# A change to a kernel

A Trainium2 kernel in Tile. Each change is traced through the code before it is run; then its result is given, and at the end why.

## The inputs

From the reference program:

~~~python
kernel_name = 'mk_perceiver_d1_seqx_r2_7116a6'
~~~

The reference program's inputs, by name, type and shape:

~~~text
x: float32 [1, 512, 512]
ctx_1024: float32 [1, 8192, 512]
L0_xattn_gamma_x: float32 [512]
L0_xattn_beta_x: float32 [512]
L0_xattn_gamma_l: float32 [512]
L0_xattn_beta_l: float32 [512]
L0_xattn_Wq: float32 [512, 512]
L0_xattn_Wkv: float32 [512, 1024]
L0_xattn_Wo: float32 [512, 512]
L0_attn_Wq: float32 [8, 512, 512]
L0_attn_bq: float32 [8, 512]
L0_attn_Wk: float32 [8, 512, 512]
L0_attn_bk: float32 [8, 512]
L0_attn_Wv: float32 [8, 512, 512]
L0_attn_bv: float32 [8, 512]
L0_attn_Wo: float32 [8, 512, 512]
L0_attn_bo: float32 [8, 512]
L0_attn_ln1_s: float32 [8, 512]
L0_attn_ln1_b: float32 [8, 512]
L0_attn_Wf1: float32 [8, 512, 2048]
L0_attn_bf1: float32 [8, 2048]
L0_attn_Wf2: float32 [8, 2048, 512]
L0_attn_bf2: float32 [8, 512]
L0_attn_ln2_s: float32 [8, 512]
L0_attn_ln2_b: float32 [8, 512]
L0_ffn_controller: float32 [512, 16, 4]
L0_ffn_f1: float32 [512, 16, 4, 64]
L0_ffn_f2: float32 [16, 4, 64, 512]
L0_ffn_bias: float32 [16, 4, 64]
~~~

## The kernel

This version passes the check below.

~~~python
from contextlib import ExitStack, nullcontext
import concourse.bass as bass
import concourse.tile as tile
from concourse import mybir
from concourse._compat import with_exitstack
from concourse.masks import make_identity
F32 = mybir.dt.float32
I32 = mybir.dt.int32
AF = mybir.ActivationFunctionType
ALU = mybir.AluOpType
AX = mybir.AxisListType
PSUM = bass.MemoryType.PSUM
DRAM = bass.MemoryType.DRAM
P = 128
D = 512
DC = D // P
T = 512
TT = T // P
CTX = 8192
BLK = 512
NBLK = CTX // BLK
SPT = 4
NT = NBLK // SPT
NCHUNK = (CTX + T) // P
HD = 64
NPAIR = 4
NL = 8
DFF = 2048
NF = DFF // P
GS = 16
NG = T // GS
NES = 64
SCALE = HD**-0.5
C_GX, C_BX, C_GL, C_BL = 0, 4, 8, 12
C_BQ, C_BK, C_BV = 16, 48, 80
C_BF1 = 112
C_EB = C_BF1 + NL * NF
C_S1, C_B1, C_S2, C_B2 = (C_EB + NES // 2 + i * NL * DC for i in range(4))
NCOL = C_B2 + NL * DC
R_BO, R_S1, R_B1, R_BF2, R_S2, R_B2 = range(6)
K_MASK, K_GM, K_TIE, K_PICK = 0, 512, 520, 536
NSQ = NES * (P // GS) // P
NC = K_PICK
NK = NC + NSQ * P
@with_exitstack
def perceiver_kernel(
    ctx: ExitStack, tc: tile.TileContext, x, cx, wq_x, wkv_x, wo_x, wq, wk, wv, wo, wf1, wf2,
    ctrl, f1, f2, cols, rows, consts, trig, out,
):
    nc = tc.nc
    def pool(name, bufs, space=None, stack=ctx, **kw):
        if space is not None:
            kw["space"] = space
        return stack.enter_context(tc.tile_pool(name=name, bufs=bufs, **kw))
    cpool = pool("const", 1)
    res = pool("res", 1)
    small = pool("small", 4)
    BIGW = DC * 512
    def big_tile(p, name):
        return p.tile([P, BIGW], F32, tag="big", name=name)
    ident = cpool.tile([P, P], F32, name="ident")
    make_identity(nc, ident)
    x_sb = res.tile([P, TT, D], F32, name="x_sb")
    col = cpool.tile([P, NCOL], F32, name="col")
    def stt(eng, out, a, c, b, op0, op1):
        if eng is nc.vector:
            return eng.scalar_tensor_tensor(out, a, c, b, op0, op1)
        eng.tensor_scalar(out, a, c, None, op0)
        return eng.tensor_tensor(out, out, b, op1)
    latest = [None]
    def rsqrt_of(var, n, eps, eng=nc.vector):
        ve = small.tile([P, n], F32, tag=f"ve{n}", name="ve")
        eng.tensor_scalar(ve, var, eps, None, ALU.add)
        vh = small.tile([P, n], F32, tag=f"vh{n}", name="vh")
        eng.tensor_scalar(vh, ve, -0.5, None, ALU.mult)
        yg = small.tile([P, n], I32, tag=f"yg{n}", name="yg")
        eng.tensor_scalar(yg, ve.bitcast(I32), -0.5, float(0x5F3759DF), ALU.mult, ALU.add)
        y = yg.bitcast(F32)
        for _ in range(3):
            t = small.tile([P, n], F32, tag=f"nt{n}", name="nt")
            if n == 1:
                stt(eng, t, y, y, vh, ALU.mult, ALU.mult)
            else:
                eng.tensor_tensor(t, y, y, ALU.mult)
                eng.tensor_tensor(t, t, vh, ALU.mult)
            y2 = small.tile([P, n], F32, tag=f"ny{n}", name="ny")
            latest[0] = stt(eng, y2, t, 1.5, y, ALU.add, ALU.mult)
            y = y2
        return y
    def moments(src, n):
        mv = small.tile([P, n, 2], F32, tag=f"mv{n}", name="mv")
        for i in range(n):
            st = small.tile([P, 6], F32, tag="st", name="st")
            nc.vector.bn_stats(st, src[:, i, :])
            nc.vector.bn_aggr(mv[:, i, :], st)
        return mv
    def normalize(dst, src, n, eps, roots=None):
        mv, r = roots or (moments(src, n), None)
        if r is None:
            r = rsqrt_of(mv[:, :, 1], n, eps)
        for i in range(n):
            last = nc.vector.tensor_scalar(
                dst[:, i, :], src[:, i, :], mv[:, i, 0:1], r[:, i : i + 1], ALU.subtract, ALU.mult
            )
        return last
    def weights(p, src, name, queue=nc.sync):
        w = big_tile(p, name)[:, : DC * 512].rearrange("p (c f) -> p c f", c=DC)
        queue.dma_start(out=w, in_=src.rearrange("(c p) f -> p c f", p=P))
        return w
    xa = ExitStack()
    wpool = pool("x_w", 1, stack=xa)
    tmp = pool("x_tmp", 1, stack=xa)
    xnp = pool("x_feat", 4, stack=xa)
    cbp = pool("x_rows", 4, stack=xa)
    xpool = pool("xattn", 1, stack=xa)
    kvp = pool("x_kv", 27, stack=xa)
    sp = pool("x_s", 18, stack=xa)
    ps_s = pool("ps_s", 5, PSUM, stack=xa)
    ps_m = pool("ps_m", 1, PSUM, stack=xa)
    ps_o = pool("ps_o", 1, PSUM, stack=xa)
    xa.enter_context(tc.manual_schedule(engines={nc.tensor.engine}))
    def rows_tile(name):
        return cbp.tile([P, D], F32, tag="rows", name=name)
    def kv_tile(name):
        return kvp.tile([P, BLK], F32, tag="kv", name=name)
    def bank(name, shape=None):
        return ps_s.tile(shape or [P, BLK], F32, tag="s", name=name)
    loaded = [None]
    def load_rows(tiles, src, engines=(nc.sync,)):
        for t, dst in enumerate(tiles):
            loaded[0] = engines[t % len(engines)].dma_start(out=dst, in_=src[t * P : (t + 1) * P, :])
    mvs, roots = {}, {}
    behind, copied, newest = [None, None], [None], [None, None]
    def queued(behind_of):
        return tc.issue_after(behind_of[0].ins) if behind_of[0] else nullcontext()
    def moments_of(b, t):
        if t == 0:
            mvs[b] = small.tile([P, TT, 2], F32, tag="mvx", name="mvx")
        st = small.tile([P, 6], F32, tag="st", name="st")
        with queued(behind):
            nc.vector.bn_stats(st, rows_of[b][t])
            nc.vector.bn_aggr(mvs[b][:, t, :], st)
    def roots_of(b):
        eng = nc.gpsimd if b > 2 else nc.vector
        with queued(behind):
            r = rsqrt_of(mvs[b][:, :, 1], TT, 1e-5, eng)
        n = small.tile([P, TT], F32, tag="nmr", name="nmr")
        stt(eng, n, mvs[b][:, :, 0], -1.0, r, ALU.mult, ALU.mult)
        roots[b] = r, n
    def centre(b, t):
        src = rows_of[b][t]
        r, n = roots[b]
        if b == 1 and t % 2:
            nc.vector.tensor_scalar(src, src, r[:, t : t + 1], n[:, t : t + 1], ALU.mult, ALU.add)
            return
        with queued(copied):
            nc.scalar.activation(src, src, AF.Identity, bias=n[:, t : t + 1], scale=r[:, t : t + 1])
    def normalizing(b):
        yield from ((1 + t // 2, moments_of, b, t) for t in range(TT))
        yield (3, roots_of, b)
        yield from ((6 + t // 2, centre, b, t) for t in range(TT))
    wkv = wpool.tile([P, 2, DC, D], F32, tag="wkv", name="wkv")
    ones = cpool.tile([P, HD], F32, name="ones")
    nc.gpsimd.memset(ones, 1.0)
    qT = xpool.tile([P, NPAIR, T], F32, tag="qT", name="qT")
    oT = [xpool.tile([P, 2, T], F32, tag=f"oT{p}", name=f"oT{p}") for p in range(2)]
    oT += [x_sb[:, 2 * i : 2 * i + 2, :] for i in range(2)]
    H2 = HD // 2
    k_sb, v_sb, xT, part, rows_of, trigs = {}, {}, {}, {}, {}, {}
    def transpose_rows(b, dc, gcol, bcol):
        tiles = rows_of[b]
        pt = bank("pt")
        for t in range(TT):
            nc.tensor.transpose(pt[:, t * P : (t + 1) * P], tiles[t][:, dc * P : (dc + 1) * P], ident)
        xT[b, dc] = xnp.tile([P, BLK], F32, tag="xn", name="xn")
        scale, shift = (col[:, c + dc : c + dc + 1] for c in (gcol, bcol))
        if b == 1 and dc % 2:
            nc.vector.tensor_scalar(xT[b, dc], pt, scale, shift, ALU.mult, ALU.add)
        else:
            nc.scalar.activation(xT[b, dc], pt, AF.Identity, bias=shift, scale=scale)
    def keys_of(b, j):
        pk = bank("pk")
        for dc in range(DC):
            nc.tensor.matmul(
                pk, wkv[:, 0, dc, j * P : (j + 1) * P], xT[b, dc], start=(dc == 0), stop=(dc == DC - 1)
            )
        half = j % 2
        if half == 0:
            for c in ("cos0", "sin0", "sin1", "cos1"):
                part[c] = tmp.tile([P, BLK], F32, tag=c, name=c)
        if b == 0:
            nc.scalar.copy(part["cos" + str(half)], pk)
        else:
            for i, c in enumerate(("cos", "sin")):
                nc.vector.tensor_tensor(part[c + str(half)], pk, trigs[b][:, i, :], ALU.mult)
        if half == 0:
            return
        lo, hi = part["cos0"], part["cos1"]
        if b:
            nc.gpsimd.tensor_tensor(lo, lo, part["sin1"], ALU.subtract)
            nc.gpsimd.tensor_tensor(hi, hi, part["sin0"], ALU.add)
        for p in (j - 1, j):
            k_sb[b, p] = kv_tile(f"k{b}_{p}")
            for h in range(2):
                src = slice((p % 2 * 2 + h) * H2, (p % 2 * 2 + h + 1) * H2)
                for i, half_of in enumerate((lo, hi)):
                    o = h * HD + i * H2
                    nc.sync.dma_start(out=k_sb[b, p][o : o + H2, :], in_=half_of[src, :])
    def values_of(b, t):
        pv = bank("pv")
        for dc in range(DC):
            nc.tensor.matmul(
                pv, xT[b, dc][:, t * P : (t + 1) * P], wkv[:, 1, dc, :], start=(dc == 0), stop=(dc == DC - 1)
            )
        for p in range(NPAIR):
            if t == 0:
                v_sb[b, p] = kv_tile(f"v{b}_{p}")
            nc.scalar.copy(v_sb[b, p][:, t * P : (t + 1) * P], pv[:, p * P : (p + 1) * P])
    wo_last, x_last = [], []
    def fetch_block(b):
        rows_of[b] = [rows_tile(f"cb{t}") for t in range(TT)]
        load_rows(
            rows_of[b], cx[(b - 1) * BLK : b * BLK, :], (nc.sync, nc.scalar) if b == 1 else (nc.sync,)
        )
        if b == 1:
            with tc.issue_after(loaded[0].ins):
                nc.scalar.dma_start(out=col, in_=cols)
            fetch_weights(0)
        trigs[b] = xpool.tile([P, 2, BLK], F32, tag="trig", name="tg", bufs=1)
        nc.sync.dma_start(out=trigs[b], in_=trig[:, b - 1])
    def normalize_block(b):
        for _, f, *a in normalizing(b):
            f(*a)
    def fetch_last():
        wo_last.extend(rows_tile(f"wo{p}") for p in range(NPAIR))
        load_rows(wo_last, wo_x)
    def fetch_weights(i):
        nc.sync.dma_start(out=wkv[:, i], in_=wkv_x[:, i * D : (i + 1) * D].rearrange("(c p) f -> p c f", p=P))
    fetch_block(1)
    rows_of[0] = [kv_tile(f"lat{t}") for t in range(TT)]
    load_rows(rows_of[0], x)
    fetch_weights(1)
    wqx = [kv_tile(f"wqx{c}") for c in range(DC)]
    load_rows(wqx, wq_x)
    normalize_block(1)
    for dc in range(DC):
        transpose_rows(1, dc, C_GX, C_BX)
    for j in range(DC):
        keys_of(1, j)
        if j == 1:
            for t in range(2):
                values_of(1, t)
    fetch_block(2)
    normalize_block(0)
    normalize_block(0)
    for t in range(2, TT):
        values_of(1, t)
    for dc in range(DC):
        transpose_rows(0, dc, C_GL, C_BL)
    for p in range(NPAIR):
        pk = bank("pq")
        for dc in range(DC):
            nc.tensor.matmul(
                pk, wqx[dc][:, p * P : (p + 1) * P], xT[0, dc], start=(dc == 0), stop=(dc == DC - 1)
            )
        nc.vector.tensor_scalar(qT[:, p, :], pk, SCALE, None, ALU.mult)
    for j in range(DC):
        keys_of(0, j)
        values_of(0, j)
    normalize_block(2)
    STEP = 3.25
    units, met, k = [], [0] * NPAIR, 0
    while min(met) < NCHUNK:
        p = k % NPAIR
        upto = min(NCHUNK, int(3 + STEP * k)) if k else 4
        if upto > met[p]:
            units.append((p, met[p], upto))
            met[p] = upto
        k += 1
    size = [c1 - c0 for p, c0, c1 in units]
    last_of = {p: max(u for u in range(len(units)) if units[u][0] == p) for p in range(NPAIR)}
    steps = [(u, i) for u, n in enumerate(size) for i in range(n)]
    end = [(sum(size[: u + 1]) - 1) // 2 for u in range(len(units))]
    todo = {}
    def at(s, f, *a):
        todo.setdefault(s, []).append((f, a))
    for b in range(2, NBLK + 1):
        begin, gap = 8 * (b - 2), 1 if b < NBLK else 2
        for dc in range(DC):
            if dc == 2 and b > 2:
                at(begin, values_of, b - 1, TT - 1)
            at(begin, transpose_rows, b, dc, C_GX, C_BX)
        at(begin, *((fetch_block, b + 1) if b < NBLK else (fetch_last,)))
        pieces = *((keys_of, j) for j in range(2)), (values_of, 0), *((keys_of, j) for j in (2, 3)), (values_of, 1), (values_of, 2)
        for j, (f, i) in enumerate(pieces, 1):
            at(begin + j * gap, f, b, i)
        for e, f, *a in normalizing(b + 1) if b < NBLK else ():
            at(begin + e, f, *a)
    at(begin + 8 * gap, values_of, NBLK, TT - 1)
    pieced = set(todo)
    scores, mx, mrow, alpha, mbc, es, po = {}, {}, {}, {}, {}, {}, {}
    def score(u, i):
        p, c0, c1 = units[u]
        b, o = divmod((c0 + i) * P, BLK)
        pc = [ps_s.tile([P, T], F32, tag="s", name="pc") for h in range(2)]
        for h in range(2):
            hs = slice(h * HD, (h + 1) * HD)
            nc.tensor.matmul(pc[h], k_sb[b, p][hs, o : o + P], qT[hs, p, :], start=True, stop=True)
        sc = scores[u, i] = sp.tile([P, 2, T], F32, tag="s", name="sc")
        for h in range(2):
            copied[0] = nc.scalar.copy(sc[:, h, :], pc[h])
            if i == 1:
                if h == 0:
                    mx[u] = xpool.tile([P, 2, T], F32, tag="mx", name="mx")
                behind[0] = nc.vector.tensor_tensor(mx[u][:, h, :], pc[h], scores[u, 0][:, h, :], ALU.max)
            elif i:
                behind[0] = nc.vector.tensor_tensor(mx[u][:, h, :], pc[h], mx[u][:, h, :], ALU.max)
    def maxima(u):
        p = units[u][0]
        new = small.tile([P, 2 * TT], F32, tag="mrow", name="mrow", bufs=8)
        for h in range(2):
            pt = bank("pmx", [P, TT, P])
            for qc in range(TT):
                nc.tensor.transpose(pt[:, qc, :], mx[u][:, h, qc * P : (qc + 1) * P], ident)
            hs = slice(h * TT, (h + 1) * TT)
            if p in mrow:
                nc.vector.tensor_reduce(pt[:, 0, :TT], pt, AX.X, ALU.max)
                newest[1] = nc.vector.tensor_tensor(new[:, hs], pt[:, 0, :TT], mrow[p][:, hs], ALU.max)
            else:
                nc.vector.tensor_reduce(new[:, hs], pt, AX.X, ALU.max)
        if p in mrow:
            a = alpha[u] = small.tile([P, 2 * TT], F32, tag="alpha", name="alpha", bufs=4)
            nc.gpsimd.tensor_tensor(a, mrow[p], new, ALU.subtract)
            nc.scalar.activation(a, a, AF.Exp)
        mrow[p] = new
    def maxima_rows(u):
        mbc[u] = ps_m.tile([P, 2, T], F32, tag="m", name="mbc")
        m = mrow[units[u][0]]
        for c in range(2 * TT):
            h, qc = divmod(c, TT)
            nc.tensor.transpose(
                mbc[u][:, h, qc * P : (qc + 1) * P], m[:, c : c + 1].to_broadcast([P, P]), ident
            )
    def shrink(u):
        p = units[u][0]
        pa = bank("pa")
        for qc in range(TT):
            for h in range(2):
                c = h * TT + qc
                nc.tensor.matmul(
                    pa[h * HD : (h + 1) * HD, qc * P : (qc + 1) * P],
                    alpha[u][:, c : c + 1].to_broadcast([P, HD]), ident,
                    start=True, stop=True,
                )
        nc.vector.tensor_tensor(
            oT[p], oT[p], pa.unsqueeze(1).to_broadcast([P, 2, T]), ALU.mult
        )
    def exponentials(u, i, late=False):
        sc = scores[u, i]
        with tc.issue_after((newest if late else behind)[1].ins):
            nc.vector.tensor_tensor(sc, sc, mbc[u], ALU.subtract)
        nc.scalar.activation(sc, sc, AF.Exp)
        if u in direct:
            return
        if i == 1:
            es[u] = (
                xpool.tile([P, 2, T], F32, tag="es", name="es") if u % 2 or units[u][2] < NCHUNK else
                xpool.tile([P, 2, BLK], F32, tag="trig", name="es", bufs=1)
            )
            nc.gpsimd.tensor_tensor(es[u], scores[u, 0], sc, ALU.add)
        elif i:
            nc.gpsimd.tensor_tensor(es[u], es[u], sc, ALU.add)
    def weigh(u, i):
        p, c0, c1 = units[u]
        b, t = divmod(c0 + i, TT)
        if i == 0:
            po[u] = bank("po") if u == len(size) - 2 else ps_o.tile([P, T], F32, tag="o", name="po")
            if u in direct:
                pds[u] = bank("pd")
        for h in range(2):
            nc.tensor.matmul(
                po[u][h * HD : (h + 1) * HD, :],
                v_sb[b, p][:, t * P + h * HD : t * P + (h + 1) * HD],
                scores[u, i][:, h, :], start=(i == 0), stop=(i == c1 - c0 - 1),
            )
        for h in range(2) if u in direct else ():
            nc.tensor.matmul(
                pds[u][h * HD : (h + 1) * HD, :], ones, scores[u, i][:, h, :],
                start=(i == 0), stop=(i == c1 - c0 - 1),
            )
        if i == c1 - c0 - 1:
            gather(oT[p][:, 0, :], po[u], u)
    outT, pds, recip, pcs = {}, {}, {}, []
    direct = {len(size) - 1}
    finals = sorted(range(NPAIR), key=lambda p: last_of[p])
    def project(ps, tiles):
        for t in tiles:
            if ps[0] == finals[0]:
                pcs.append(bank("pc") if t == TT - 1 else ps_s.tile([P, D], F32, tag="s", name="pc"))
            for p in ps:
                nc.tensor.matmul(
                    pcs[t], outT[p][:, t * P : (t + 1) * P], wo_last[p],
                    start=(p == finals[0]), stop=(p == finals[-1]),
                )
    def gather(dst, src, u):
        if u in alpha:
            nc.vector.tensor_tensor(dst, src, dst, ALU.add)
        else:
            nc.scalar.copy(dst, src)
    def sums(u):
        p = units[u][0]
        pd = pds[u] if u in direct else bank("pd")
        for h in range(2) if u not in direct else ():
            nc.tensor.matmul(pd[h * HD : (h + 1) * HD, :], ones, es[u][:, h, :], start=True, stop=True)
        gather(oT[p][:, 1, :], pd, u)
    def sums_by_query(u):
        p = units[u][0]
        pt = bank("psr", [P, TT, P])
        for qc in range(TT):
            nc.tensor.transpose(pt[:, qc, :], oT[p][:, 1, qc * P : (qc + 1) * P], ident)
        recip[p] = small.tile([P, TT, 2], F32, tag="recip", name="recip", bufs=2)
        nc.vector.reciprocal(recip[p], pt[:, :, 0:P:HD])
    def ones_over(u):
        p = units[u][0]
        pb = bank("pb")
        for qc in range(TT):
            for h in range(2):
                nc.tensor.matmul(
                    pb[h * HD : (h + 1) * HD, qc * P : (qc + 1) * P],
                    recip[p][:, qc, h : h + 1].to_broadcast([P, HD]), ident,
                    start=True, stop=True,
                )
        outT[p] = kv_tile(f"out{p}")
        nc.vector.tensor_tensor(outT[p], oT[p][:, 0, :], pb, ALU.mult)
    late_maxima, late_exponentials, late_weigh = (
        (lambda u: maxima(u)), (lambda u, i: exponentials(u, i, True)), (lambda u, i: weigh(u, i))
    )
    last = -1
    for u, n in enumerate(size):
        at(end[u], maxima if end[u] in pieced else late_maxima, u)
        at(end[u] + 1, maxima_rows, u)
        if units[u][1]:
            at(end[u] + 2, shrink, u)
        span = size[u + 1] if u + 1 < len(size) else n
        first = last + 1 if u + 2 < len(size) else 0
        for i in range(n):
            d = end[u] + 1 + i * span // n // 2
            at(d, late_exponentials if d in end[-3:] else exponentials, u, i)
            last = max(d + 1, first)
            at(last, late_weigh if u == len(size) - 2 and last == end[-1] else weigh, u, i)
        at(last, sums, u)
        if u == last_of[units[u][0]] and u + 1 < len(size):
            at(last + 1, sums_by_query, u)
            at(last + 2, ones_over, u)
    rank = {maxima_rows: 0, maxima: 2, exponentials: 3, shrink: 4, ones_over: 4, weigh: 5, sums: 6, late_weigh: 6.5, late_maxima: 7, late_exponentials: 8}
    for d in range(max(todo) + 1):
        behind[1] = behind[0]
        for s in steps[2 * d : 2 * d + 2]:
            score(*s)
        for f, a in sorted(todo.get(d, []), key=lambda e: rank.get(e[0], 1)):
            f(*a)
    x_last.extend(kv_tile(f"xl{t}") for t in range(TT))
    load_rows(x_last, x)
    sums_by_query(len(size) - 1)
    project(finals[:3], (0,))
    ones_over(len(size) - 1)
    rooted = {}
    for t in range(TT):
        project(finals[3:] if t == 0 else finals, (t,))
        with tc.issue_after(latest[0].ins) if t else nullcontext():
            nc.vector.tensor_tensor(x_sb[:, t, :], pcs[t], x_last[t], ALU.add)
        if t == 0:
            mv = moments(x_sb[:, :1], 1)
            rooted[0] = mv, rsqrt_of(mv[:, :, 1], 1, 1e-5)
    xa.close()
    big = pool("big", 2 * NT, reuse_waits="tile")
    def layer_weights(l):
        w = [weights(big, m[l], f"{n}{l}") for m, n in ((wk, "wk"), (wq, "wq"), (wv, "wv"), (wo, "wo"))]
        w.append([weights(big, wf1[l][:, i * 512 : (i + 1) * 512], f"w1_{l}_{i}") for i in range(4)])
        w.append([weights(big, wf2[l][i * 512 : (i + 1) * 512, :], f"w2_{l}_{i}") for i in range(4)])
        return w
    first = layer_weights(0)
    fc_ = pool("f_c", 1)
    w_c = fc_.tile([P, DC, NES], F32, name="w_c")
    nc.sync.dma_start(out=w_c, in_=ctrl.rearrange("(c p) e -> p c e", p=P))
    cst = fc_.tile([P, NC], F32, name="cst")
    nc.sync.dma_start(out=cst, in_=consts[:, :NC])
    pick = fc_.tile([NES, NSQ, P], F32, name="pick")
    nc.sync.dma_start(
        out=pick, in_=consts[:NES, K_PICK : K_PICK + NSQ * P].rearrange("s (q r) -> s q r", q=NSQ)
    )
    perm = fc_.tile([NES, T], F32, name="perm")
    def transpose_into(dst, src, t, space, tag):
        pt = space.tile([P, DC, P], F32, tag=tag, name="pt")
        for dc in range(DC):
            nc.tensor.transpose(pt[:, dc, :], src[:, dc * P : (dc + 1) * P], ident)
        nc.scalar.copy(dst[:, :, t * P : (t + 1) * P], pt)
    with ExitStack() as s_:
        mm = pool("ps_mm", 5, PSUM, stack=s_)
        acc = pool("ps_acc", 3, PSUM, stack=s_)
        cpl = pool("s_cur", 2, stack=s_)
        rpool = pool("s_rows", 1, stack=s_)
        gpool = pool("s_g", 4, stack=s_)
        hpool = pool("s_h", NF, stack=s_)
        e_ = ExitStack()
        qkv = pool("s_qkv", 2, stack=e_, side="right")
        fea = pool("s_fea", 4, stack=e_, side="right")
        H = T // 2
        EARLY = 5
        ncol = rpool.tile([P, C_BV - C_BQ], F32, name="ncol")
        nc.vector.tensor_scalar(ncol, col[:, C_BQ:C_BV], -1.0, None, ALU.mult)
        def elu1(ps, c, e, accum=None):
            n = ps.shape[-1]
            m = qkv.tile([P, n], F32, tag=f"m{n}", name="m")
            nc.scalar.activation(m, ps, AF.Relu, bias=ncol[:, c - C_BQ : c - C_BQ + 1], scale=-1.0)
            r = qkv.tile([P, n], F32, tag=f"r{n}", name="r")
            nc.scalar.activation(r, ps, AF.Relu, bias=col[:, c : c + 1])
            nc.scalar.activation(m, m, AF.Exp, scale=-1.0)
            nc.vector.scalar_tensor_tensor(m, m, -1.0, r, ALU.add, ALU.add)
            if accum is None:
                nc.vector.tensor_scalar(e, m, 1.0, None, ALU.add)
            else:
                nc.vector.tensor_scalar(e, m, 1.0, None, ALU.add, ALU.add, accum_out=accum)
        def feature(ps, w, c0, xT, t0=0, n=T):
            for dc in range(DC):
                nc.tensor.matmul(
                    ps[:, t0 : t0 + n], w[:, dc, c0 : c0 + P], xT[:, dc, t0 : t0 + n],
                    start=(dc == 0), stop=(dc == DC - 1),
                )
        def features(chunks, xT, turns, done):
            held = [(mm.tile([P, T], F32, tag="mm", name="ps"), *c) for c in chunks[:EARLY]]
            def tile_of(t, chunks_):
                for i in chunks_:
                    ps, w, c0 = held[i]
                    feature(ps, w, c0, xT, t * P, P)
                    if t % 2:
                        done(i, ps, (t - 1) * P, H)
            def half(t0, chunks_):
                for i in chunks_:
                    ps, w, c0 = held[i]
                    feature(ps, w, c0, xT, t0, H)
                    done(i, ps, t0, H)
            if 1 in turns:
                tile_of(0, (0, 1))
                turns[1]()
                tile_of(0, (2,))
                tile_of(1, (0, 1, 2))
            else:
                half(0, (0, 1, 2))
            half(0, (3,))
            turns[2]()
            half(0, (4,))
            turns[3]()
            tile_of(2, (0, 1))
            tile_of(3, (0, 1))
            half(H, (2, 3, 4))
            for i, (w, c0) in enumerate(chunks[EARLY:], EARLY):
                ps = mm.tile([P, T], F32, tag="mm", name="ps")
                feature(ps, w, c0, xT)
                done(i, ps, 0, T)
        def finish(ps, old, bias, t, eng):
            g = gpool.tile([P, D], F32, tag="g", name="g")
            nc.vector.tensor_tensor(g, ps, bias, ALU.add)
            nc.scalar.activation(g, g, AF.Gelu_apprx_tanh)
            nc.vector.tensor_tensor(g, g, old[:, t, :], ALU.add)
            mv = small.tile([P, 1, 2], F32, tag="mv1", name="mv")
            st = small.tile([P, 6], F32, tag="st", name="st")
            nc.vector.bn_stats(st, g)
            nc.vector.bn_aggr(mv[:, 0, :], st)
            r = rsqrt_of(mv[:, :, 1], 1, 1e-6)
            if eng is None:
                return g, mv[:, 0, 0:1], r
            if eng is nc.vector:
                last = nc.vector.tensor_scalar(g, g, mv[:, 0, 0:1], r, ALU.subtract, ALU.mult)
            else:
                n = small.tile([P, 1], F32, tag="nmr1", name="nmr")
                last = nc.vector.scalar_tensor_tensor(n, mv[:, 0, 0:1], -1.0, r, ALU.mult, ALU.mult)
                nc.scalar.activation(g, g, AF.Identity, bias=n, scale=r)
            return g, last
        def affine(dst, g, scale, shift):
            nc.vector.tensor_tensor(dst, g, scale, ALU.mult)
            nc.vector.tensor_tensor(dst, dst, shift, ALU.add)
        def turn(dst, g, t, c_scale, c_shift):
            pt = acc.tile([P, DC, P], F32, tag="acc", name="pt")
            for dc in range(DC):
                nc.tensor.transpose(pt[:, dc, :], g[:, dc * P : (dc + 1) * P], ident)
            for dc in range(DC):
                nc.scalar.activation(
                    dst[:, dc, t * P : (t + 1) * P], pt[:, dc, :], AF.Identity,
                    bias=col[:, c_shift + dc : c_shift + dc + 1], scale=col[:, c_scale + dc : c_scale + dc + 1],
                )
        def returned(t, chunks, pf=None):
            pf = acc.tile([P, D], F32, tag="acc", name="pf") if pf is None else pf
            for fc in chunks:
                nc.tensor.matmul(
                    pf, hT[fc][:, t * P : (t + 1) * P], w_2[fc // 4][:, fc % 4, :],
                    start=(fc == 0), stop=(fc == NF - 1),
                )
            return pf
        cur = cpl.tile([P, TT, D], F32, tag="cur", name="cur0")
        curT = cpl.tile([P, DC, T], F32, tag="curT", name="curT0")
        last = None
        for t in range(TT):
            with tc.issue_after(last.ins) if t else nullcontext():
                last = normalize(cur[:, t : t + 1], x_sb[:, t : t + 1], 1, 1e-5, rooted.get(t))
        s_.enter_context(tc.manual_schedule(engines={nc.tensor.engine}))
        transpose_into(curT, cur[:, 0, :], 0, acc, "acc")
        turns = {t: lambda dst=curT, src=cur[:, t, :], t=t: transpose_into(dst, src, t, acc, "acc") for t in (1, 2, 3)}
        for l in range(NL):
            w_k, w_q, w_v, w_o, w_1, w_2 = layer_weights(l) if l else first
            row = []
            for i in range(6):
                rt = rpool.tile([P, D], F32, tag="row", name=f"row{l}_{i}", bufs=9)
                nc.scalar.dma_start(out=rt, in_=rows[l, i].partition_broadcast(P))
                row.append(rt)
            kf, ksum, qf, y, vt = {}, {}, {}, {}, {}
            def taken(i, ps, t0, n):
                ac = i % DC
                ts = slice(t0, t0 + n)
                ps = ps[:, ts]
                if i < DC:
                    if t0 == 0:
                        kf[ac] = fea.tile([P, T], F32, tag="k", name="kf")
                        ksum[ac] = small.tile([P, 3], F32, tag="ksum", name="ksum", bufs=6)
                    k = ksum[ac]
                    elu1(ps, C_BK + l * DC + ac, kf[ac][:, ts], k[:, t0 // H : t0 // H + 1])
                    if t0:
                        nc.vector.tensor_tensor(k[:, 2:3], k[:, 0:1], k[:, 1:2], ALU.add)
                elif i < 2 * DC:
                    if t0 == 0:
                        qf[ac] = fea.tile([P, T], F32, tag="q", name="qf", bufs=2)
                    elu1(ps, C_BQ + l * DC + ac, qf[ac][:, ts])
                    if t0 + n == T:
                        y[ac] = fea.tile([P, T], F32, tag="y", name="y")
                        nc.vector.tensor_scalar(y[ac], qf[ac], ksum[ac][:, 2:3], 1e-6, ALU.mult, ALU.add)
                        nc.vector.reciprocal(y[ac], y[ac])
                        nc.gpsimd.tensor_tensor(y[ac], qf[ac], y[ac], ALU.mult)
                else:
                    c = C_BV + l * DC + ac
                    kvs = small.tile([P, 1], F32, tag="kvs", name="kvs")
                    nc.vector.scalar_tensor_tensor(
                        kf[ac], ps, col[:, c : c + 1], kf[ac], ALU.add, ALU.mult, accum_out=kvs
                    )
                    nc.vector.tensor_scalar(y[ac], y[ac], kvs, None, ALU.mult)
                    vt[ac] = y[ac]
            chunks = [(w, ac * P) for w in (w_k, w_q, w_v) for ac in range(DC)]
            features(chunks, curT, turns, taken)
            mid = cpl.tile([P, TT, D], F32, tag="cur", name="mid")
            midT = cpl.tile([P, DC, T], F32, tag="curT", name="midT")
            c1, c2 = (C_S1 + l * DC, C_B1 + l * DC), (C_S2 + l * DC, C_B2 + l * DC)
            gs = {}
            for t in range(TT):
                po = acc.tile([P, D], F32, tag="acc", name=f"po_{l}_{t}")
                for ac in range(DC):
                    if t == TT - 1 and ac == 2:
                        turn(midT, gs[0], 0, *c1)
                    nc.tensor.matmul(
                        po, vt[ac][:, t * P : (t + 1) * P], w_o[:, ac, :], start=(ac == 0), stop=(ac == DC - 1)
                    )
                gs[t], last = finish(po, cur, row[R_BO], t, nc.scalar)
            turns = {t: lambda dst=midT, g=gs[t], t=t, c=c1: turn(dst, g, t, *c) for t in (1, 2, 3)}
            hT = {}
            def hidden(fc, ps, t0, n):
                if t0 == 0:
                    hT[fc] = hpool.tile([P, T], F32, tag="h", name="h")
                ts = slice(t0, t0 + n)
                c = C_BF1 + l * NF + fc
                nc.scalar.activation(
                    hT[fc][:, ts], ps[:, ts], AF.Gelu_apprx_tanh, bias=col[:, c : c + 1]
                )
            features([(w_1[fc // 4], (fc % 4) * P) for fc in range(NF)], midT, turns, hidden)
            with tc.issue_after(last.ins):
                for t in range(TT):
                    affine(mid[:, t, :], gs[t], row[R_S1], row[R_B1])
            cur = cpl.tile([P, TT, D], F32, tag="cur", name="cur")
            if l + 1 == NL:
                break
            curT = cpl.tile([P, DC, T], F32, tag="curT", name="curT")
            for t in range(TT):
                pf = returned(t, range(NF))
                gs[t], last = finish(pf, mid, row[R_BF2], t, nc.vector)
                affine(cur[:, t, :], gs[t], row[R_S2], row[R_B2])
                if t and t < 3:
                    turn(curT, gs[t - 1], t - 1, *c2)
            turns = {t: lambda dst=curT, g=gs[t], t=t, c=c2: turn(dst, g, t, *c) for t in (2, 3)}
        e_.close()
        fs = pool("f_sel", 1, stack=s_, side="right")
        ft = pool("f_t", 2, stack=s_, side="right")
        w_f1 = [weights(big, f1[:, i * 512 : (i + 1) * 512], f"f1_{i}") for i in range(8)]
        z, zT = cur, cpl.tile([P, DC, T], F32, tag="curT", name="zT")
        selT = [fs.tile([P, NES, NG], F32, name=f"selT{dc}") for dc in range(DC)]
        GT = P // GS
        bds = {}
        def token_of(shape, name):
            return rpool.tile(shape, F32, tag="row", name=name, bufs=9)
        for t in range(TT):
            nc.gpsimd.tensor_tensor(x_sb[:, t, :], x_sb[:, t, :], row[R_B2], ALU.add)
        def renewed(t):
            g, mean, r = finish(pfs[t], mid, row[R_BF2], t, None)
            nc.vector.scalar_tensor_tensor(g, g, mean, row[R_S2], ALU.subtract, ALU.mult)
            nc.vector.scalar_tensor_tensor(x_sb[:, t, :], g, r, x_sb[:, t, :], ALU.mult, ALU.add)
            normalize(z[:, t : t + 1], x_sb[:, t : t + 1], 1, 1e-5)
        def turned(t):
            transpose_into(zT, z[:, t, :], t, mm, "mm")
        def chosen(t):
            ts = slice(t * P, (t + 1) * P)
            pl = mm.tile([NES, P], F32, tag="mm", name="pl")
            for dc in range(DC):
                nc.tensor.matmul(pl, w_c[:, dc, :], zT[:, dc, ts], start=(dc == 0), stop=(dc == DC - 1))
            lg = ft.tile([NES, GT, GS], F32, tag="lg", name="lg")
            nc.vector.tensor_tensor(
                lg, pl.rearrange("p (g s) -> p g s", s=GS),
                cst[:NES, K_TIE : K_TIE + GS].unsqueeze(1).to_broadcast([NES, GT, GS]), ALU.add,
            )
            gm = ft.tile([NES, GT], F32, name="gm")
            nc.vector.tensor_reduce(gm, lg, AX.X, ALU.max)
            nc.vector.tensor_tensor(
                perm[:, ts].rearrange("p (g s) -> p g s", s=GS), lg,
                gm.unsqueeze(2).to_broadcast([NES, GT, GS]), ALU.is_equal,
            )
        def spread(t):
            pp = mm.tile([P, NES], F32, tag="mm", name="pp")
            nc.tensor.transpose(pp, perm[:, t * P : (t + 1) * P], ident[:NES, :NES])
            bds[t] = token_of([P, NES, GT], "bd")
            nc.vector.tensor_tensor(
                bds[t], pp.unsqueeze(2).to_broadcast([P, NES, GT]),
                cst[:, K_GM : K_GM + GT].unsqueeze(1).to_broadcast([P, NES, GT]), ALU.mult,
            )
        def selected(t, dc):
            psl = mm.tile([P, NES, GT], F32, tag="mm", name="psl")
            nc.tensor.matmul(
                psl.rearrange("p e g -> p (e g)"), z[:, t, dc * P : (dc + 1) * P],
                bds[t].rearrange("p e g -> p (e g)"), start=True, stop=True,
            )
            eng = nc.vector.tensor_copy if (t, dc) in by_dve else nc.scalar.copy
            eng(selT[dc].rearrange("p e (g t) -> p e g t", t=TT)[:, :, :, t], psl)
        by_dve = (0, 0), (3, 0), (3, 2)
        px = []
        def taking(q):
            pe = mm.tile([P, T], F32, tag="mm", name="pe")
            nc.tensor.matmul(pe, pick[:, q, :], perm, start=True, stop=True)
            px.append(token_of([P, T], f"px{q}"))
            nc.vector.tensor_tensor(px[q], pe, cst[:, K_MASK : K_MASK + T], ALU.mult)
        pfs = {}
        between = {
            (2, 0): ((turned, 0),), (2, 1): ((chosen, 0),), (2, 2): ((spread, 0),),
            (3, 0): ((turned, 1),), (3, 1): ((chosen, 1),), (3, 2): ((spread, 1),),
        }
        for t in range(TT):
            for i in range(4):
                pfs[t] = returned(t, range(4 * i, 4 * i + 4), pfs.get(t))
                for f, *a in between.get((t, i), ()):
                    f(*a)
            renewed(t)
        w_f2 = []
        for o in range(4):
            w_f2.append([hpool.tile([P, D], F32, tag="h", name=f"f2_{o}_{k}") for k in range(4)])
            for k in range(4):
                nc.sync.dma_start(out=w_f2[o][k], in_=f2[o * 512 + k * P : o * 512 + (k + 1) * P, :])
        for o in (4, 5):
            w = cpl.tile([P, DC, D], F32, tag=("curT", "cur")[o % 2], name=f"f2_{o}")
            nc.sync.dma_start(out=w, in_=f2[o * 512 : (o + 1) * 512, :].rearrange("(c p) f -> p c f", p=P))
            w_f2.append([w[:, k, :] for k in range(4)])
        turned(2)
        selected(0, 0)
        chosen(2)
        for dc in range(1, DC):
            selected(0, dc)
        spread(2)
        for dc in range(DC):
            selected(1, dc)
        for dc in range(2):
            selected(2, dc)
        turned(3)
        selected(2, 2)
        chosen(3)
        selected(2, 3)
        spread(3)
        taking(0)
        for dc in range(DC):
            selected(3, dc)
        for q in range(1, NSQ):
            taking(q)
        inn = [token_of([P, 4 * (P // NG), NG], f"inn{i}") for i in range(2)]
        it2 = [
            cpl.tile([P, TT, D], F32, tag=("curT", "cur")[q % 2], name=f"it2_{q}") for q in range(NSQ)
        ]
        po = [
            (acc if t < 3 else mm).tile([P, D], F32, tag="acc" if t < 3 else "mm", name=f"po_f{t}")
            for t in range(TT)
        ]
        pics = {}
        def inner(o):
            pi = mm.tile([P, 2, HD], F32, tag="mm", name="pi")
            for e in range(2):
                for dc in range(DC):
                    for k in range(4):
                        c = 2 * k + e
                        nc.tensor.matmul(
                            pi[k * NG : (k + 1) * NG, e, :], selT[dc][:, 8 * o + c, :],
                            w_f1[o][:, dc, c * HD : (c + 1) * HD], start=(dc == 0), stop=(dc == DC - 1),
                        )
            pics[o] = ft.tile([P, 2, HD], F32, tag="lg", name="pic")
            nc.scalar.copy(pics[o], pi)
        def features_first(o):
            pt = mm.tile([P, 4, NG], F32, tag="mm", name="pti")
            nc.tensor.transpose(
                pt.rearrange("p k g -> p (k g)"), pics[o].rearrange("p e f -> p (e f)"), ident
            )
            i = inn[o // 4][:, 4 * (o % 4) : 4 * (o % 4) + 4, :]
            bcol = col[:, C_EB + 4 * o : C_EB + 4 * o + 4]
            nc.vector.tensor_tensor(i, pt, bcol.unsqueeze(2).to_broadcast([P, 4, NG]), ALU.add)
            nc.vector.tensor_scalar(i, i, 0.0, None, ALU.max)
        def outer(o):
            pis = [mm.tile([P, D], F32, tag="mm", name=f"pis{e}") for e in range(2)]
            for k in range(4):
                for e in range(2):
                    hs = slice(e * HD, (e + 1) * HD)
                    nc.tensor.matmul(
                        pis[e][k * NG : (k + 1) * NG, :], inn[o // 4][hs, 4 * (o % 4) + k, :], w_f2[o][k][hs, :],
                        start=True, stop=True,
                    )
            for e in range(2):
                it = token_of([P, D], "it") if e else gpool.tile([P, D], F32, tag="g", name="it")
                (nc.scalar.copy if e else nc.vector.tensor_copy)(it, pis[e])
                j = 2 * (o % 2) + e
                for t in range(TT):
                    (nc.sync if e else nc.gpsimd).dma_start(
                        out=it2[o // 2][j * NG : (j + 1) * NG, t, :],
                        in_=it.rearrange("(r t) d -> t r d", t=TT)[t],
                    )
        def returning(q):
            for t in range(TT):
                nc.tensor.matmul(
                    po[t], px[q][:, t * P : (t + 1) * P], it2[q][:, t, :], start=(q == 0), stop=(q == NSQ - 1)
                )
        NO = NES // 8
        for o in range(NO + 2):
            if o < NO:
                inner(o)
            if o < 2:
                w = weights(big, f2[(6 + o) * 512 : (7 + o) * 512, :], f"f2_{6 + o}", nc.scalar)
                w_f2.append([w[:, k, :] for k in range(4)])
            if 0 <= o - 1 < NO:
                features_first(o - 1)
            if o == 7:
                returning(0)
            if o >= 2:
                outer(o - 2)
        for q in range(1, NSQ):
            returning(q)
        for t in range(TT):
            y = gpool.tile([P, D], F32, tag="g", name="y")
            nc.vector.tensor_tensor(y, po[t], x_sb[:, t, :], ALU.add)
            (nc.scalar if t % 2 else nc.sync).dma_start(out=out[t * P : (t + 1) * P, :], in_=y)
def _constants():
    import numpy as np
    f = np.float32
    c = np.zeros((P, NK), f)
    rows = np.arange(P)
    c[:, K_MASK : K_MASK + T] = np.arange(T)[None, :] // GS % (P // GS) == rows[:, None] % (P // GS)
    c[:, K_GM : K_GM + P // GS] = np.arange(P // GS)[None, :] == rows[:, None] // GS
    c[:, K_TIE : K_TIE + GS] = np.linspace(0.0, 1e-6, GS).astype(f)
    j, k = rows // NG, rows % NG // (P // GS)
    for q in range(NSQ):
        c[8 * (2 * q + j // 2) + j % 2 + 2 * k, K_PICK + q * P + rows] = 1.0
    inv = (f(1.0) / np.power(f(10000.0), np.arange(0, HD, 2, dtype=f) / f(HD))).astype(f)
    theta = np.arange(CTX, dtype=f)[None, :] * inv[rows % (HD // 2)][:, None]
    trig = np.stack([np.cos(theta), np.sin(theta)], 1).astype(f)
    trig = trig.reshape(P, 2, NBLK, BLK).transpose(0, 2, 1, 3)
    return c, np.ascontiguousarray(trig)
def kernel(**inputs):
    import numpy as np
    import concourse.bacc as bacc
    from concourse.bass_utils import run_bass_kernel_spmd
    a = {k: np.asarray(v) for k, v in inputs.items()}
    xa, at, ff = ({k[len(s):]: v for k, v in a.items() if k.startswith(s)} for s in ("L0_xattn_", "L0_attn_", "L0_ffn_"))
    def by_feature(v):
        return v.reshape(-1, P).T
    cols = np.concatenate(
        [by_feature(v) for v in (
            xa["gamma_x"], xa["beta_x"], xa["gamma_l"], xa["beta_l"],
            at["bq"], at["bk"], at["bv"], at["bf1"], ff["bias"],
            at["ln1_s"], at["ln1_b"], at["ln2_s"], at["ln2_b"],
        )], axis=1,
    )
    rows = np.stack([at[k] for k in ("bo", "ln1_s", "ln1_b", "bf2", "ln2_s", "ln2_b")], axis=1)
    consts, trig = _constants()
    halves = np.arange(D).reshape(2, 4, 2, HD // 2).transpose(0, 2, 1, 3).reshape(D)
    halves = np.concatenate([halves, D + np.arange(D)])
    send = {
        "x": a["x"].reshape(T, D), "cx": a["ctx_1024"].reshape(CTX, D),
        "wq_x": xa["Wq"], "wkv_x": xa["Wkv"][:, halves], "wo_x": xa["Wo"],
        "wq": at["Wq"], "wk": at["Wk"], "wv": at["Wv"], "wo": at["Wo"], "wf1": at["Wf1"], "wf2": at["Wf2"],
        "ctrl": ff["controller"].reshape(D, NES), "f1": ff["f1"].reshape(D, NES * HD),
        "f2": ff["f2"].reshape(NES * HD, D),
        "cols": cols, "rows": rows, "consts": consts, "trig": trig,
    }
    nc = bacc.Bacc("TRN2", target_bir_lowering=False, num_devices=1)
    arrays, args = {}, []
    for name, v in send.items():
        v = np.ascontiguousarray(v)
        arrays[f"in_{name}"] = v
        args.append(
            nc.dram_tensor(f"in_{name}", v.shape, mybir.dt.from_np(v.dtype), kind="ExternalInput").ap()
        )
    out = nc.dram_tensor("out_0", (T, D), F32, kind="ExternalOutput")
    args.append(out.ap())
    with tile.TileContext(nc) as tc:
        perceiver_kernel(tc, *args)
    r = run_bass_kernel_spmd(nc, [arrays], core_ids=[0])
    return r.results[0]["out_0"].reshape(1, T, D)
~~~

## The check

Each version is built for the chip and then run in the instruction-level simulator with its race detector on. The run must end, and the outputs must be finite and agree with the reference within bounds. A version can fail by a data race, a semaphore race, a deadlock, NaN or inf, wrong values, a read of memory that it has not written, or a refusal by the build. The simulator fills memory that was never written with NaN and refuses most reads of bytes that still belong to an earlier tile. Tile gives a tile its slot at its first write; tiles of one tag take their slots in the order in which the code first writes them, while other ready work may be reordered; a deadlock over slots is found when the kernel is built.

## Change 1, to the kernel above

~~~diff
--- before.py
+++ after.py
@@ -558,6 +558,82 @@
                 ps = mm.tile([P, T], F32, tag="mm", name="ps")
                 feature(ps, w, c0, xT)
                 done(i, ps, 0, T)
+        class Seven:
+            def __init__(self, chunks, xT, sums_w, sums_x, tiles, out):
+                self.chunks, self.xT, self.tiles, self.out = chunks, xT, tiles, out
+                self.sw = sums_w.rearrange("p t d -> p (t d)").rearrange(
+                    "p (b s k m) -> p b s k m", b=2, s=4, k=2
+                )
+                self.sx = sums_x.rearrange("p c t -> p (c t)").rearrange("p (s k t) -> p s k t", s=4, k=2)
+                self.held, self.ps, self.o = {}, {}, {}
+            def a(self, p, i, j):
+                w, c0 = self.chunks[2 * p + i]
+                return w[:, 2 * j : 2 * j + 2, c0 : c0 + P]
+            def b(self, i, j, t0=0, n=H):
+                return self.xT[:, 2 * i : 2 * i + 2, j * H + t0 : j * H + t0 + n]
+            def weight_sums(self, p, which):
+                if 2 * p >= len(self.chunks):
+                    return
+                s1, s2, s3, s4 = (self.sw[:, p % 2, i] for i in range(4))
+                of = {
+                    1: (s1, self.a(p, 1, 0), self.a(p, 1, 1), ALU.add),
+                    2: (s2, s1, self.a(p, 0, 0), ALU.subtract),
+                    3: (s3, self.a(p, 0, 0), self.a(p, 1, 0), ALU.subtract),
+                    4: (s4, self.a(p, 0, 1), s2, ALU.subtract),
+                }
+                for i in which:
+                    nc.gpsimd.tensor_tensor(*of[i])
+            def token_sums(self, t):
+                t1, t2, t3, t4 = (self.sx[:, i, :, t * P : (t + 1) * P] for i in range(4))
+                (b11, b12), (b21, b22) = ((self.b(i, j, t * P, P) for j in range(2)) for i in range(2))
+                nc.vector.tensor_tensor(t1, b12, b11, ALU.subtract)
+                nc.vector.tensor_tensor(t2, b22, t1, ALU.subtract)
+                nc.gpsimd.tensor_tensor(t3, b22, b12, ALU.subtract)
+                return nc.vector.tensor_tensor(t4, b21, t2, ALU.subtract)
+            def product(self, ps, lhs, rhs):
+                for k in range(2):
+                    nc.tensor.matmul(ps, lhs[:, k], rhs[:, k], start=(k == 0), stop=(k == 1))
+            def bank(self, *halves):
+                b = acc.tile([P, 2, H], F32, tag="acc", name="pw")
+                for j, h in enumerate(halves):
+                    self.ps[h] = b[:, j, :]
+            def p12(self, p, t0=0, n=H):
+                if t0 == 0:
+                    self.held[p] = mm.tile([P, 2, H], F32, tag="mm", name="ps")
+                p1, p2 = (self.held[p][:, j, :] for j in range(2))
+                for j, ps in enumerate((p1, p2)):
+                    self.product(ps[:, t0 : t0 + n], self.a(p, 0, j), self.b(j, 0, t0, n))
+                if t0 + n == H:
+                    o0, o1 = self.o[p] = self.tiles(p)
+                    nc.scalar.copy(o1[:, :H], p1)
+                    nc.vector.tensor_tensor(o0[:, :H], o1[:, :H], p2, ALU.add)
+                    self.out(2 * p, o0[:, :H])
+            def p6(self, p, t0=0, n=H):
+                self.product(self.ps[p, 6][:, t0 : t0 + n], self.sw[:, p % 2, 1], self.sx[:, 1, :, t0 : t0 + n])
+                if t0 + n == H:
+                    o0, o1 = self.o[p]
+                    nc.vector.tensor_tensor(o0[:, H:], o1[:, :H], self.ps[p, 6], ALU.add)
+            def p7(self, p):
+                self.product(self.ps[p, 7], self.sw[:, p % 2, 2], self.sx[:, 2])
+                o0, o1 = self.o[p]
+                nc.vector.tensor_tensor(o1[:, :H], o0[:, H:], self.ps[p, 7], ALU.add)
+            def p5(self, p, t0=0, n=H):
+                self.product(self.ps[p, 5][:, t0 : t0 + n], self.sw[:, p % 2, 0], self.sx[:, 0, :, t0 : t0 + n])
+            def add5(self, p):
+                o0, o1 = self.o[p]
+                nc.vector.tensor_tensor(o1[:, H:], o1[:, :H], self.ps[p, 5], ALU.add)
+                nc.vector.tensor_tensor(o0[:, H:], o0[:, H:], self.ps[p, 5], ALU.add)
+            def p3(self, p):
+                self.product(self.ps[p, 3], self.sw[:, p % 2, 3], self.b(1, 1))
+                o = self.o[p][0][:, H:]
+                nc.vector.tensor_tensor(o, o, self.ps[p, 3], ALU.add)
+                self.out(2 * p, o)
+            def p4(self, p):
+                ps = self.held[p][:, 1, :]
+                self.product(ps, self.a(p, 1, 1), self.sx[:, 3])
+                o = self.o[p][1]
+                nc.vector.tensor_tensor(o[:, :H], o[:, :H], ps, ALU.add)
+                self.out(2 * p + 1, o)
         def finish(ps, old, bias, t, eng):
             g = gpool.tile([P, D], F32, tag="g", name="g")
             nc.vector.tensor_tensor(g, ps, bias, ALU.add)
@@ -660,15 +736,60 @@
                 gs[t], last = finish(po, cur, row[R_BO], t, nc.scalar)
             turns = {t: lambda dst=midT, g=gs[t], t=t, c=c1: turn(dst, g, t, *c) for t in (1, 2, 3)}
             hT = {}
-            def hidden(fc, ps, t0, n):
-                if t0 == 0:
+            def hidden(fc, h):
+                c = C_BF1 + l * NF + fc
+                nc.scalar.activation(h, h, AF.Gelu_apprx_tanh, bias=col[:, c : c + 1])
+            def hidden_tiles(p):
+                for fc in (2 * p, 2 * p + 1):
                     hT[fc] = hpool.tile([P, T], F32, tag="h", name="h")
-                ts = slice(t0, t0 + n)
-                c = C_BF1 + l * NF + fc
-                nc.scalar.activation(
-                    hT[fc][:, ts], ps[:, ts], AF.Gelu_apprx_tanh, bias=col[:, c : c + 1]
-                )
-            features([(w_1[fc // 4], (fc % 4) * P) for fc in range(NF)], midT, turns, hidden)
+                return hT[2 * p], hT[2 * p + 1]
+            s7 = Seven(
+                [(w_1[fc // 4], (fc % 4) * P) for fc in range(NF)], midT, big_tile(big, "sw").rearrange("p (t d) -> p t d", t=TT), big_tile(big, "sx").rearrange("p (t d) -> p t d", t=DC), hidden_tiles, hidden
+            )
+            for p in range(2):
+                s7.weight_sums(p, (1, 2, 3, 4))
+                s7.p12(p, 0, P)
+            turns[1]()
+            s7.p12(2, 0, P)
+            for p in range(3):
+                s7.p12(p, P, P)
+            s7.p12(3)
+            turns[2]()
+            s7.token_sums(0)
+            s7.p12(4)
+            turns[3]()
+            last = s7.token_sums(1)
+            for i in (5, 6):
+                s7.bank((0, i), (1, i))
+                for p in range(2):
+                    (s7.p5 if i == 5 else s7.p6)(p, 0, P)
+            for f in (s7.p5, s7.p6):
+                for p in range(2):
+                    f(p, P, P)
+            s7.bank((0, 7), (1, 7))
+            for p in range(2):
+                s7.p7(p)
+                s7.add5(p)
+                s7.weight_sums(p + 2, (1, 2, 3))
+            for p in range(2):
+                s7.p4(p)
+            s7.bank((0, 3), (1, 3))
+            for p in range(2):
+                s7.p3(p)
+                s7.weight_sums(p + 2, (4,))
+            for p in range(2, NF // 2):
+                if p > 2:
+                    s7.p12(p + 2) if p + 2 < NF // 2 else None
+                s7.bank((p, 6), (p, 7))
+                s7.p6(p)
+                s7.p7(p)
+                s7.bank((p, 5), (p, 3))
+                s7.p5(p)
+                s7.add5(p)
+                s7.weight_sums(p + 2, (1, 2, 3))
+                s7.p3(p)
+                s7.weight_sums(p + 2, (4,))
+                s7.p4(p)
             with tc.issue_after(last.ins):
                 for t in range(TT):
                     affine(mid[:, t, :], gs[t], row[R_S1], row[R_B1])
~~~

### Trace

1. The hunks in order.
- Hunk 1 adds class `Seven`: a seven-product block scheme over a chunk pair. It uses `sw` (weight sums), `sx` (token sums), PSUM tags `mm` and `acc`, and GpSimd, Vector, Scalar and TensorE instructions.
- Hunk 2 replaces `hidden` with an in-place Gelu and adds `hidden_tiles` (tag `h`).
- Hunk 2 also takes `big_tile(big, "sw")` and `big_tile(big, "sx")` from tag `big`.
- Hunk 2 replaces the `features(...)` call for the FFN with an explicit schedule, and rebinds `last` to `s7.token_sums(1)`.

2. Shapes. `sw` is [P, 4, 512] = 2048 fp32, and its view is b=2, s=4, k=2, m=128: 2·4·2·128 = 2048. `sx` is s=4, k=2, t=256: 2048. `a(p,i,j)` takes chunk 2p+i and feature blocks 2j, 2j+1, giving [P,2,128]. Chunks 2p and 2p+1 stay inside one `w_1[fc // 4]`. For p=0 and p=1 that tile is `w_1[0]`; p=7 reads `w_1[3]`. `weight_sums(p+2)` for p=6,7 returns at `if 2 * p >= len(self.chunks)`. Shapes and indices hold.

3. Algebra of the weight side. s1=A21+A22, s2=s1−A11, s3=A11−A21, s4=A12−s2. With t1=B12−B11, t2=B22−t1, t3=B22−B12, t4=B21−t2, the outputs are C11=P1+P2, C21=P1+P6+P7+P4, C22=P1+P6+P7+P5 and C12=P1+P6+P5+P3. In the code, `o1[:, :H]` holds P1, `p6` puts P1+P6 in `o0[:, H:]`, `p7` puts P1+P6+P7 in `o1[:, :H]`, and `add5` fills `o1[:, H:]` before `p4` adds to `o1[:, :H]`. The intended scheme is correct.

4. Do the names b11..b22 hold those blocks? The line is `(b11, b12), (b21, b22) = ((self.b(i, j, t * P, P) for j in range(2)) for i in range(2))`. The outer unpack consumes the outer generator fully before either inner one runs. The inner bodies read `i` late from a shared cell, which then holds 1. So b11=b(1,0) and b12=b(1,1), the same as b21 and b22. Then t1=B22−B21, t2=B21, t3=0, t4=0. C12, C21 and C22 would be finite and wrong. This is a value fault, met only if the kernel runs.

5. Slots of tag `big`. `big = pool("big", 2 * NT, ...)`, with NBLK = 8192//512 = 16 and NT = 16//4 = 4, so there are 8 slots. `layer_weights(0)` first writes 12 tiles in this order: wk0, wq0, wv0, wo0, w1_0_0..3, w2_0_0..3. `sw` and `sx` are thirteenth and fourteenth. Each tile is 2048·4 = 8192 bytes.

6. Hand run for layer 0. The first eight writes take all 8 slots: wk, wq, wv, wo and four w1. Once the K, Q and V features and the output projection have read their weights, four slots come free and the four w2 tiles take them. Tiles of one tag are first written in code order, and every w2 DMA is written before `nc.gpsimd.tensor_tensor(*of[i])` writes `sw`. So at that write the slots hold w1_0_0..3 and w2_0_0..3: eight of eight.

7. Question: can one of those eight be released before `sw` is written?
- w2 tiles are read by `returned(...)` through `w_2[fc // 4][:, fc % 4, :]`, which needs all `hT`. `hT[0]` is completed only by `p3(0)`, which reads `self.sw[:, p % 2, 3]`. These wait on `sw`.
- w1_0_0 is read by `weight_sums(0)`, whose output is `sw` itself, and by `self.product(ps, self.a(p, 1, 1), self.sx[:, 3])` in `p4(0)` and `p4(1)`. It waits on `sw` and `sx`.
- w1_0_1 is read by `weight_sums(2)`, which writes `sw` again. w1_0_2 and w1_0_3 are read by the sums of pairs 4..7 likewise.

No tile among the eight can be released without a write to `sw`, and that write needs a ninth slot. The cycle is closed.

8. Could a different order open it? Only if `sw` and `sx` took the slots of wk and wq ahead of the w2 tiles. The first-write order within the tag excludes that. Freeing wk..wo supplies exactly four slots, and w2_0_0..3 precede `sw` in the queue for them. `reuse_waits="tile"` concerns the waits at reuse; it adds no slot to the count of 8.

9. Remaining places: PSUM tag `mm`, 5 bufs. `p12` holds pairs 0..4, five tiles. `p12(5)` comes at p=3, after `p4(0)` and `p4(1)` have freed their banks. No cycle there.

10. PSUM tag `acc`, 3 bufs. Banks (0,5),(1,5), then 6, then 7 take three slots once the transposes of `turns` are read. Bank 3 follows `add5(0)` and `add5(1)`, which finish the 5 bank. For p=2, bank (6,7) follows the readers of the older 6 bank. No cycle.

11. Accumulation bits. Two halves share a bank and each group starts with `start=(k == 0)`. The Trainium skill's PSUM page says that such a start clears bits over the whole bank, not data. Groups are issued one after the other (k=0, k=1, then the next half), so no open group loses its bits. `p4` overwrites half 1 of the held bank after `o0` has read P2, an ordering Tile tracks. Closed.

12. Engines. The GpSimd sums read `w_1`, `sw`, `xT` and write `sw` or `sx`, all SBUF. The Vector adds take one PSUM operand each, as in `o1[:, :H], self.ps[p, 6]`. `o0[:, :H] = o1[:, :H] + p2` also has one. Legal.

13. Overwrites in `sw`. `weight_sums(p + 2, (1, 2, 3))` comes after `p5`, `p6` and `p7` of pair p, and `(4,)` after `p3(p)`. Pair p+2 uses the same b index. s4 of pair p+2 reads s2 of pair p+2, already written. Closed.

14. Weighing. The slot cycle on tag `big` at the first write of `sw` in layer 0 is certain on every schedule the rules allow, and it is found when the kernel is built. The late-bound `i` in `token_sums` would give wrong values, but nothing would run to show them. The forecast is a deadlock over slots: `sw` waits for a slot that only its own readers and dependents can free.

Verdict before the run: it deadlocks (chance of passing: 2 in 100).

### Result

The version deadlocked.

~~~text
DeadlockException: Deadlock detected!
Tile sw_8714 (needed by I-8716, InstTensorTensor from kernel.py::585) is waiting for a slot of tag 'big' of pool 'big' (bufs=8); all of that tag's slots are held by w1_0_0_8170, w1_0_1_8172, w1_0_2_8174, w1_0_3_8176, w2_0_0_8178, w2_0_1_8180, w2_0_2_8182, w2_0_3_8184.
Tile row1_4_9287 (needed by I-9288, InstDMACopy from kernel.py::690) is waiting for a slot of tag 'row' of pool 's_rows' (bufs=9); all of that tag's slots are held by row0_1_8304, row0_2_8306, row0_3_8308, row0_4_8310, row0_5_8312, row1_0_9279, row1_1_9281, row1_2_9283, row1_3_9285.
If the tiles on a line above must be live at the same time, raise bufs= for their tag or give some of them another tag.
  line 1030, in kernel: with tile.TileContext(nc) as tc:
~~~

## Trying a fix

Steps 5 to 8 found this: `sw_8714` is a ninth tile for the 8 slots of tag `big`, held by `w1_0_0` to `w1_0_3` and `w2_0_0` to `w2_0_3`. The `row1_4_9287` line follows from it, since `affine` waits on `last`. Step 4's late-bound `i` is mended too.

~~~diff
--- before.py
+++ after.py
@@ -586,5 +586,5 @@
             def token_sums(self, t):
                 t1, t2, t3, t4 = (self.sx[:, i, :, t * P : (t + 1) * P] for i in range(4))
-                (b11, b12), (b21, b22) = ((self.b(i, j, t * P, P) for j in range(2)) for i in range(2))
+                (b11, b12), (b21, b22) = [[self.b(i, j, t * P, P) for j in range(2)] for i in range(2)]
                 nc.vector.tensor_tensor(t1, b12, b11, ALU.subtract)
                 nc.vector.tensor_tensor(t2, b22, t1, ALU.subtract)
@@ -745,5 +745,7 @@
                 return hT[2 * p], hT[2 * p + 1]
             s7 = Seven(
-                [(w_1[fc // 4], (fc % 4) * P) for fc in range(NF)], midT, big_tile(big, "sw").rearrange("p (t d) -> p t d", t=TT), big_tile(big, "sx").rearrange("p (t d) -> p t d", t=DC), hidden_tiles, hidden
+                [(w_1[fc // 4], (fc % 4) * P) for fc in range(NF)], midT,
+                cpl.tile([P, TT, D], F32, tag="cur", name="sw"),
+                cpl.tile([P, DC, T], F32, tag="curT", name="sx"), hidden_tiles, hidden
             )
             for p in range(2):
~~~

Tags `cur` and `curT` have 2 slots each. `sw` takes the one beside `cur`; `mid`, first written later, takes the slot of `cur` after `finish`. `sx` follows `curT` after the V features, and the next `cur` and `curT` come after the products. SBUF use does not grow, and the lists bind `i` at once. The remaining risk is a numerical or scheduling fault in the unrun seven-product code, which looks small. Chance of passing: 88 in 100.

The patched version passed the check.

The pass confirms that the build gets its slots and that the outputs agree. The patch cures both faults and keeps the seven products and every slot of `big` for weights. The two edits ran only together, so neither is proven alone; the patched version was not run on a chip. `affine` explains only `row0_1` and `row0_2`; `row0_3` to `row0_5` are read after the FFN.

## Why change 1 failed

A tile that waits for a slot gets one only if at least one holder can finish its last use without that tile. This comes from the check's text: a slot is given at the first write, and the first writes of a tag keep code order. Before the change, tag `big` held only weights, and the reads that free them needed no later tile of that tag.

The second rule is Python's: an inner generator reads `i` when it is consumed, and the outer unpacking has by then run to its end.

On a chip. The build stops while the instructions are being ordered, so no program exists and nothing reaches a chip.

On a chip. The build stops while the instructions are being ordered, so no program exists and nothing reaches a chip.

The trace in hindsight. The forecast was right. Step 7 decided it, with steps 5 and 6 supplying the count. The trace did not mention the `row` tag, whose nine holders (five of layer 0, four of layer 1) stand on the second blocked line.

Step 4 named a second fault. The patched version builds lists, which read `i` at once, and its values agree. The old line's wrong values were never run, since the build stopped first.

To carry over. When a change adds a tile to a tag whose slots are all taken, list the holders at the new tile's first write and check that at least one can finish its last use without that tile.
